# A change to a kernel

A Trainium2 kernel in Tile for eight cores. Each change is traced through the code before it is run; then its result is given, and at the end why.

## The inputs

From the reference program:

~~~python
kernel_name = 'mk_decoder_preln_d1_seqx_r4_e0f460'
~~~

The reference program's inputs, by name, type and shape, before any split over the cores:

~~~text
x: bfloat16 [16, 256, 512]
ctx_2048: bfloat16 [16, 256, 512]
L0_attn_q_w: bfloat16 [512, 512]
L0_attn_q_b: bfloat16 [512]
L0_attn_k_w: bfloat16 [512, 512]
L0_attn_k_b: bfloat16 [512]
L0_attn_v_w: bfloat16 [512, 512]
L0_attn_v_b: bfloat16 [512]
L0_attn_o_w: bfloat16 [512, 512]
L0_attn_o_b: bfloat16 [512]
L0_xattn_ssm_kernel: bfloat16 [32, 512]
L0_xattn_D: bfloat16 [32]
L0_ffn_w_gate_up: bfloat16 [2816, 512]
L0_ffn_w_down: bfloat16 [512, 1408]
~~~

## The kernel

This version passes the check below. Lines that stand in the diff are not repeated here, as marked.

~~~python
import concourse.bass as bass
import concourse.tile as tile
from concourse import mybir
from concourse.masks import make_identity
BF = mybir.dt.bfloat16
F16 = mybir.dt.float16
F32 = mybir.dt.float32
AF = mybir.ActivationFunctionType
OP = mybir.AluOpType
AX = mybir.AxisListType
ALL8 = ("core_a", "core_b", "hbm")
GROUPS = [list(range(8))]
SCALE = 1.0 / 32**0.5
LN_EPS = 1e-5
Q_EPS = 1e-8
QMAX = 127.0
MAGIC32 = 12582912.0
MAGIC16 = 1536.0
KS = 64.0
WS = 64.0
def input_shard_spec():
    return {
        "x": (ALL8, None, None),
        "ctx_2048": (ALL8, None, None),
        "L0_ffn_w_gate_up": (ALL8, None),
        "L0_ffn_w_down": (ALL8, None),
    }
def win(ap, off, dims):
    return bass.AP(ap.tensor, ap.offset + off, [list(ap.ap[0])] + [list(d) for d in dims])
def kernel(tc, ins, outs):
    nc = tc.nc
    V, A, G, T, S = nc.vector, nc.scalar, nc.gpsimd, nc.tensor, nc.sync
    x_d, c_d = ins["x"], ins["ctx_2048"]
    out = outs[0]
    from contextlib import ExitStack
    with ExitStack() as top:
        cp = top.enter_context(tc.sbuf_pool(name="const", bufs=1))
# ... lines 38 to 86 stand in the diff
            r = wk.tile([128, 1], F32, name=name, bufs=4)
            G.tensor_tensor(r[:], ve[:], nhalf[:], OP.pow)
            return r
        def ln_stats(src, nm):
            st = wk.tile([128, 6], F32, name="bst")
            V.bn_stats(st[:], src)
# ... lines 93 to 371 stand in the diff
                for kc in range(4):
                    T.matmul(pg[:], lhsT=xqT[:, kc, :], rhs=W1[:, rr, kc * 352 : kc * 352 + 352], start=(kc == 0), stop=(kc == 3))
# ... lines 374 to 407 stand in the diff
~~~

## The check

Each version is built for the chip and then run in the instruction-level simulator with its race detector on. The run must end, and the outputs must be finite and agree with the reference within bounds. A version can fail by a data race, a semaphore race, a deadlock, NaN or inf, wrong values, a read of memory that it has not written, or a refusal by the build. The simulator fills memory that was never written with NaN and refuses most reads of bytes that still belong to an earlier tile. Tile gives a tile its slot at its first write; tiles of one tag take their slots in the order in which the code first writes them, while other ready work may be reordered; a deadlock over slots is found when the kernel is built. The race detector takes semaphore waits and drains, with what follows from them, as order. Queue order serves between TensorE's matmuls and transposes, except in the row-tile case below; on another engine it does not order a compute instruction's write after an earlier compute instruction's read, whatever the distance. It also counts as data races, when nothing orders them, two engines on one PSUM bank and 32-partition quadrant, reads included; two matmuls from different row tiles of one tiling mode into one bank and quadrant; and two Pool instructions in which different Q7 cores both read or both write the same 16 partitions, the cores being counted from each operand's start partition. A wait on an engine's compute instruction covers its earlier compute instructions. Most reads of SBUF or PSUM bytes last written under another tensor's name are refused, padding included.

## Change 1, to the kernel above

~~~diff
--- before.py
+++ after.py
@@ -38,49 +38,24 @@
         wk = top.enter_context(tc.sbuf_pool(name="work", bufs=2))
         ps = top.enter_context(tc.psum_pool(name="ps", bufs=4))
         dp = top.enter_context(tc.tile_pool(name="dr", bufs=1, space=bass.MemoryType.DRAM))
-        xs = [cp.tile([128, 512], BF, name=f"xs{t}") for t in range(4)]
-        for t in range(4):
-            S.dma_start(out=xs[t][:], in_=x_d[t // 2, (t % 2) * 128 : (t % 2) * 128 + 128, :])
-        kpad = cp.tile([32, 640], F16, name="kpad")
-        kraw = cp.tile([32, 512], BF, name="kraw")
-        dcol = cp.tile([32, 1], F32, name="dcol")
-        A.dma_start(out=kraw[:], in_=ins["L0_xattn_ssm_kernel"][:, :])
-        G.dma_start(out=dcol[:], in_=ins["L0_xattn_D"][:].unsqueeze(1))
-        WT = {n: cp.tile([128, 4, 512], BF, name=f"wt_{n}") for n in "qkvo"}
         W1 = cp.tile([128, 8, 1408], F16, name="W1")
         W2 = cp.tile([128, 8, 704], BF, name="W2")
-        Y8 = cp.tile([128, 2, 2, 64, 64], F16, name="Y8")
+        WTo = cp.tile([128, 4, 512], BF, name="WTo")
         x1 = [cp.tile([128, 512], F32, name=f"x1_{t}") for t in range(4)]
+        mts = [cp.tile([128, 128], BF, name=f"mt{t}") for t in range(4)]
         ident = cp.tile([128, 128], BF, name="ident")
         ident16 = cp.tile([128, 128], F16, name="ident16")
-        make_identity(nc, ident[:])
-        V.tensor_copy(ident16[:], ident[:])
-        mask = cp.tile([128, 128], BF, name="mask")
-        G.memset(mask[:], 0.0)
-        G.affine_select(out=mask[:], in_=mask[:], pattern=[[-1, 128]], compare_op=OP.is_ge,
-                        fill=-1e30, base=0, channel_multiplier=1)
-        maskT = cp.tile([128, 128], BF, name="maskT")
-        G.memset(maskT[:], 0.0)
-        G.affine_select(out=maskT[:], in_=maskT[:], pattern=[[1, 128]], compare_op=OP.is_ge,
-                        fill=-1e30, base=0, channel_multiplier=-1)
-        E0 = cp.tile([128, 128], BF, name="E0")
-        V.memset(E0[:], 0.0)
-        V.memset(E0[0:1, :], 1.0)
+        MB = cp.tile([128, 4, 128], BF, name="MB")
+        MTB = cp.tile([128, 4, 128], BF, name="MTB")
         Egc = cp.tile([128, 4], BF, name="Egc")
         Eg = cp.tile([128, 4, 128], BF, name="Eg")
-        with nc.allow_low_precision("0/1 values"):
-            V.tensor_reduce(out=Egc[:], in_=ident[:].rearrange("p (r g) -> p g r", r=4)[:, 0:4, :],
-                            axis=AX.X, op=OP.add)
-        V.tensor_copy(Eg[:], Egc[:].unsqueeze(2).broadcast_to([128, 4, 128]))
         nhalf = cp.tile([128, 1], F32, name="nhalf")
-        V.memset(nhalf[:], -0.5)
+        m1536 = cp.tile([128, 1], F32, name="m1536")
+        p1536 = cp.tile([128, 1], F32, name="p1536")
         qb = cp.tile([128, 4], BF, name="qb")
         kb = cp.tile([128, 4], BF, name="kb")
-        vbz = cp.tile([128, 4, 128], BF, name="vbz")
-        crow = cp.tile([128, 512], F16, name="crow")
-        obz = cp.tile([128, 512], BF, name="obz")
-        V.memset(vbz[:], 0.0)
-        V.memset(obz[:], 0.0)
+        qbs = cp.tile([128, 4], F32, name="qbs")
+        kbs = cp.tile([128, 4], F32, name="kbs")
         def rstd(mv, name):
             ve = wk.tile([128, 1], F32, name="ve")
             G.tensor_scalar(ve[:], mv[:, 1:2], LN_EPS, None, OP.add)
@@ -93,279 +68,316 @@
             mv = wk.tile([128, 2], F32, name=f"mv{nm}", bufs=4)
             V.bn_aggr(mv[:], st[:])
             return mv, rstd(mv, f"r{nm}")
-        with ExitStack() as att:
-            ap_ = att.enter_context(tc.sbuf_pool(name="att", bufs=1))
-            xT = ap_.tile([128, 4, 512], F16, name="xT")
-            qT = ap_.tile([128, 4, 512], F16, name="qT")
-            kT = ap_.tile([128, 4, 512], F16, name="kT")
-            Vg = ap_.tile([128, 4, 16, 33], F16, name="Vg")
-            kv = [ap_.tile([128, 2, 64, 40], F16, name=f"kv{h}") for h in range(2)]
-            with ExitStack() as early:
-                ep = early.enter_context(tc.sbuf_pool(name="early", bufs=1))
-                wn = {}
-                for n, eng in (("q", S), ("k", A), ("v", S)):
-                    wn[n] = ep.tile([128, 4, 512], BF, name=f"wn_{n}")
-                    eng.dma_start(out=wn[n][:], in_=ins[f"L0_attn_{n}_w"][:, :].rearrange("(m p) d -> p m d", p=128))
-                cx = [ep.tile([128, 512], BF, name=f"cx{t}") for t in range(4)]
-                for t in range(4):
-                    S.dma_start(out=cx[t][:], in_=c_d[t // 2, (t % 2) * 128 : (t % 2) * 128 + 128, :])
-                A.dma_start(out=qb[:], in_=ins["L0_attn_q_b"][:].rearrange("(m p) -> p m", p=128))
-                A.dma_start(out=kb[:], in_=ins["L0_attn_k_b"][:].rearrange("(m p) -> p m", p=128))
-                w1n = [ep.tile([128, 512], BF, name=f"w1n{i}") for i in range(3)]
-                for i, n in enumerate((128, 128, 96)):
-                    S.dma_start(out=w1n[i][0:n, :], in_=ins["L0_ffn_w_gate_up"][i * 128 : i * 128 + n, :])
-                w2n = ep.tile([64, 1408], BF, name="w2n")
-                S.dma_start(out=w2n[:], in_=ins["L0_ffn_w_down"][:, :])
-                wn["o"] = ep.tile([128, 4, 512], BF, name="wn_o")
-                S.dma_start(out=wn["o"][:], in_=ins["L0_attn_o_w"][:, :].rearrange("(m p) d -> p m d", p=128))
-                S.dma_start(out=vbz[:, :, 0:1], in_=ins["L0_attn_v_b"][:].rearrange("(m p) -> p m", p=128).unsqueeze(2))
-                S.dma_start(out=obz[0:1, :], in_=ins["L0_attn_o_b"][:].unsqueeze(0))
-                V.memset(kpad[:, 0:128], 0.0)
-                A.mul(kpad[:, 128:640], kraw[:], 1.0 / KS)
-                V.tensor_tensor(dcol[:], kraw[:, 0:1], dcol[:], OP.add)
-                V.tensor_scalar(kpad[:, 128:129], dcol[:], 1.0 / KS, None, OP.mult)
-                ks = dp.tile([32, 640], F16, name="ks")
-                S.dma_start(out=ks[:, :], in_=kpad[:])
-                def transpose4(src, evac):
-                    p = ps.tile([128, 4, 128], F16, name="m")
-                    for c in range(4):
-                        T.transpose(p[:, c, :], src[:, c * 128 : c * 128 + 128], ident16[:])
-                    evac(p)
-                for t in range(4):
-                    mv, r = ln_stats(xs[t][:], "1")
-                    xn = wk.tile([128, 512], F16, name="xn")
-                    V.tensor_scalar(xn[:], xs[t][:], mv[:, 0:1], r[:], OP.subtract, OP.mult)
-                    transpose4(xn, lambda p: V.tensor_copy(xT[:, :, t * 128 : t * 128 + 128], p[:]))
-                def wtrans(n):
-                    for h in range(2):
-                        p = ps.tile([128, 2, 512], BF, name="m")
-                        for k2 in range(2):
-                            for m in range(4):
-                                kc = h * 2 + k2
-                                T.transpose(p[:, k2, m * 128 : m * 128 + 128], wn[n][:, m, kc * 128 : kc * 128 + 128], ident[:])
-                        (A.copy if h else V.tensor_copy)(WT[n][:, h * 2 : h * 2 + 2, :], p[:])
-                qbs = cp.tile([128, 4], F32, name="qbs")
-                kbs = cp.tile([128, 4], F32, name="kbs")
-                V.tensor_scalar(qbs[:], qb[:], SCALE, None, OP.mult)
-                V.tensor_copy(kbs[:], kb[:])
-                V.memset(Vg[:, :, :, 32:33], 1.0)
-                for n in "qkv":
-                    wtrans(n)
+        def transpose4(src, evac):
+            p = ps.tile([128, 4, 128], F16, name="m")
+            for c in range(4):
+                T.transpose(p[:, c, :], src[:, c * 128 : c * 128 + 128], ident16[:])
+            evac(p)
+        ap_ = top.enter_context(tc.sbuf_pool(name="att", bufs=1))
+        qT = ap_.tile([128, 4, 2, 2, 128], F16, name="qT")
+        kT = ap_.tile([128, 4, 2, 2, 128], F16, name="kT")
+        Vg = ap_.tile([128, 4, 16, 33], F16, name="Vg")
+        kv = [ap_.tile([128, 2, 64, 40], F16, name=f"kv{h}") for h in range(2)]
+        Y8 = [ap_.tile([128, 2, 64, 64], F16, name=f"Y8{h}") for h in range(2)]
+        pp = top.enter_context(tc.sbuf_pool(name="pt", bufs=1))
+        def attention(b, half):
+            t = 2 * b + half
+            mt = mts[t]
+            def masked(sb, M, ng, w):
+                for c in range(4):
+                    for r in range(4):
+                        rs = slice(32 * r, 32 * r + 32)
+                        T.matmul(sb[r][:, :, w - 128 + 32 * c : w - 96 + 32 * c], lhsT=M[rs, c, :],
+                                 rhs=ident[rs, rs].unsqueeze(1).broadcast_to([32, ng, 32]),
+                                 start=(c == 0), stop=False, skip_group_check=True)
+            ng = 2 if half else 4
+            w = 128 * (half + 1)
+            for g0 in range(0, 4, ng):
+                sb = [ps.tile([128, ng, w], F32, name="s") for r in range(4)]
+                masked(sb, MB, ng, w)
+                for gi in range(ng):
+                    for r in range(4):
+                        rs = slice(32 * r, 32 * r + 32)
+                        T.matmul(sb[r][:, gi, :].rearrange("p (a k) -> p a k", k=128), lhsT=qT[rs, g0 + gi, half, b, :],
+                                 rhs=kT[rs, g0 + gi, 0 : half + 1, b, :], start=False, stop=(gi == ng - 1), skip_group_check=True)
+                with nc.allow_low_precision("row max rounded to bf16"):
+                    for r in range(4):
+                        V.tensor_reduce(out=mt[:, 32 * r + g0 : 32 * r + g0 + ng], in_=sb[r][:], axis=AX.X, op=OP.max, negate=True)
+            p = ps.tile([128, 128], BF, name="m")
+            T.transpose(p[:], mt[:], ident[:])
+            mT = pp.tile([128, 128], BF, name="mT", bufs=2)
+            V.tensor_copy(mT[:], p[:])
+            P = []
+            for kt in range(half + 1):
+                sb = [ps.tile([128, 4, 128], F32, name="s") for r in range(4)]
+                if kt == half:
+                    masked(sb, MTB, 4, 128)
+                for g in range(4):
+                    for r in range(4):
+                        rs = slice(32 * r, 32 * r + 32)
+                        T.matmul(sb[r][:, g, :], lhsT=kT[rs, g, kt, b, :], rhs=qT[rs, g, half, b, :],
+                                 start=(g == 0 and kt != half), stop=False, skip_group_check=True)
+                    for r in range(4):
+                        rs = slice(32 * r, 32 * r + 32)
+                        T.matmul(sb[r][:, g, :], lhsT=Eg[rs, g, :], rhs=mT[rs, :], start=False, stop=(g == 3), skip_group_check=True)
+                Pt = pp.tile([128, 16, 128], F16, name="P", bufs=3)
+                for r in range(4):
+                    A.activation(Pt[:].rearrange("p (g r) q -> p r g q", r=4)[:, r], sb[r][:], AF.Exp)
+                P.append(Pt)
+            on = pp.tile([128, 16, 32], F16, name="on", bufs=2)
+            for hh in range(2):
+                p = ps.tile([128, 8, 33], F32, name="m")
+                for h8 in range(8):
+                    h = hh * 8 + h8
+                    for kt in range(half + 1):
+                        T.matmul(p[:, h8, :], lhsT=P[kt][:, h, :], rhs=Vg[:, 2 * b + kt, h, :],
+                                 start=(h8 == 0 and kt == 0), stop=(kt == half), skip_group_check=True)
+                rc = pp.tile([128, 8, 1], F32, name="rc", bufs=2)
+                V.reciprocal(rc[:], p[:, :, 32:33])
+                V.tensor_tensor(on[:, hh * 8 : hh * 8 + 8, :], p[:, :, 0:32], rc[:].broadcast_to([128, 8, 32]), OP.mult)
+            oT = pp.tile([128, 4, 128], F16, name="oT", bufs=2)
+            transpose4(on[:].rearrange("p h d -> p (h d)"), lambda p: A.copy(oT[:], p[:]))
+            p = ps.tile([128, 512], F32, name="m")
+            for kc in range(4):
+                T.matmul(p[:], lhsT=oT[:, kc, :], rhs=WTo[:, kc, :], start=(kc == 0), stop=(kc == 3))
+            V.tensor_tensor(x1[t][:], p[:], x1[t][:], OP.add)
+        with ExitStack() as early:
+            ep = early.enter_context(tc.sbuf_pool(name="early", bufs=1))
+            xs = [ep.tile([128, 512], BF, name=f"xs{t}") for t in range(4)]
+            wn = {}
+            def loadw(n, eng):
+                wn[n] = ep.tile([128, 4, 512], BF, name="wn", bufs=3)
+                eng.dma_start(out=wn[n][:], in_=ins[f"L0_attn_{n}_w"][:, :].rearrange("(m p) d -> p m d", p=128))
+            def loadx(t):
+                S.dma_start(out=xs[t][:], in_=x_d[t // 2, (t % 2) * 128 : (t % 2) * 128 + 128, :])
+            loadx(0)
+            loadw("q", A)
+            loadx(2)
+            loadx(1)
+            loadw("k", S)
+            loadx(3)
+            A.dma_start(out=qb[:], in_=ins["L0_attn_q_b"][:].rearrange("(m p) -> p m", p=128))
+            A.dma_start(out=kb[:], in_=ins["L0_attn_k_b"][:].rearrange("(m p) -> p m", p=128))
+            loadw("v", S)
+            kpad = ep.tile([32, 640], F16, name="kpad")
+            kraw = ep.tile([32, 512], BF, name="kraw")
+            dcol = ep.tile([32, 1], F32, name="dcol")
+            S.dma_start(out=kraw[:], in_=ins["L0_xattn_ssm_kernel"][:, :])
+            G.dma_start(out=dcol[:], in_=ins["L0_xattn_D"][:].unsqueeze(1))
+            cx = [ep.tile([128, 512], BF, name=f"cx{t}") for t in range(4)]
+            for t in (0, 2, 1, 3):
+                S.dma_start(out=cx[t][:], in_=c_d[t // 2, (t % 2) * 128 : (t % 2) * 128 + 128, :])
+            w1n = [ep.tile([128, 512], BF, name=f"w1n{i}") for i in range(3)]
+            for i, n in enumerate((128, 128, 96)):
+                S.dma_start(out=w1n[i][0:n, :], in_=ins["L0_ffn_w_gate_up"][i * 128 : i * 128 + n, :])
+            w2n = ep.tile([64, 1408], BF, name="w2n")
+            S.dma_start(out=w2n[:], in_=ins["L0_ffn_w_down"][:, :])
+            vb = ep.tile([128, 4], BF, name="vb")
+            S.dma_start(out=vb[:], in_=ins["L0_attn_v_b"][:].rearrange("(m p) -> p m", p=128))
+            obB = ep.tile([128, 512], BF, name="obB")
+            S.dma_start(out=obB[:], in_=ins["L0_attn_o_b"][:].unsqueeze(0).broadcast_to([128, 512]))
+            loadw("o", S)
+            V.memset(nhalf[:], -0.5)
+            make_identity(nc, ident[:])
+            V.tensor_copy(ident16[:], ident[:])
+            V.memset(m1536[:], -MAGIC16)
+            V.memset(p1536[:], MAGIC16)
+            V.tensor_scalar(qbs[:], qb[:], SCALE, None, OP.mult)
+            V.tensor_copy(kbs[:], kb[:])
+            V.memset(Vg[:, :, :, 32:33], 1.0)
+            for M, sgn in ((MB, 1), (MTB, -1)):
+                G.memset(M[:], 0.0)
+                for r in range(4):
+                    rs = slice(32 * r, 32 * r + 32)
+                    G.affine_select(out=M[rs], in_=M[rs], pattern=[[-32 * sgn, 4], [sgn, 128]], compare_op=OP.is_ge,
+                                    fill=-1e30, base=0, channel_multiplier=-sgn)
+            with nc.allow_low_precision("0/1 values"):
+                V.tensor_reduce(out=Egc[:], in_=ident[:].rearrange("p (r g) -> p g r", r=4)[:, 0:4, :], axis=AX.X, op=OP.add)
+            V.tensor_copy(Eg[:], Egc[:].unsqueeze(2).broadcast_to([128, 4, 128]))
+            for t in range(4):
+                V.memset(mts[t][:], 0.0)
+            xT = ep.tile([128, 4, 2, 2, 128], F16, name="xT")
+            WT = {n: ep.tile([128, 4, 512], BF, name=f"wt_{n}") for n in "qkv"}
+            WT["o"] = WTo
+            def ln1(t):
+                mv, r = ln_stats(xs[t][:], "1")
+                xn = wk.tile([128, 512], F16, name="xn")
+                V.tensor_scalar(xn[:], xs[t][:], mv[:, 0:1], r[:], OP.subtract, OP.mult)
+                transpose4(xn, lambda p: V.tensor_copy(xT[:, :, t % 2, t // 2, :], p[:]))
+            def wtrans(n):
+                for h in range(2):
+                    p = ps.tile([128, 2, 512], BF, name="m")
+                    for k2 in range(2):
+                        for m in range(4):
+                            kc = h * 2 + k2
+                            T.transpose(p[:, k2, m * 128 : m * 128 + 128], wn[n][:, m, kc * 128 : kc * 128 + 128], ident[:])
+                    (A.copy if h else V.tensor_copy)(WT[n][:, h * 2 : h * 2 + 2, :], p[:])
+            def qk(half):
+                for m in range(4):
+                    p = ps.tile([128, 2, 256], F32, name="m")
+                    for i, n in enumerate("qk"):
+                        for kc in range(4):
+                            T.matmul(p[:, i, :], lhsT=WT[n][:, kc, m * 128 : m * 128 + 128],
+                                     rhs=xT[:, kc, half].rearrange("p b t -> p (b t)"), start=(kc == 0), stop=(kc == 3))
+                    A.activation(qT[:, m, half].rearrange("p b t -> p (b t)"), p[:, 0, :], AF.Identity, bias=qbs[:, m : m + 1], scale=SCALE)
+                    V.tensor_scalar(kT[:, m, half].rearrange("p b t -> p (b t)"), p[:, 1, :], kbs[:, m : m + 1], None, OP.add)
+            def vproj(half):
                 for b in range(2):
-                    sl = slice(b * 256, b * 256 + 256)
-                    for m in range(4):
-                        p = ps.tile([128, 2, 256], F32, name="m")
-                        for i, n in enumerate("qk"):
-                            for kc in range(4):
-                                T.matmul(p[:, i, :], lhsT=WT[n][:, kc, m * 128 : m * 128 + 128], rhs=xT[:, kc, sl],
-                                         start=(kc == 0), stop=(kc == 3))
-                        A.activation(qT[:, m, sl], p[:, 0, :], AF.Identity, bias=qbs[:, m : m + 1], scale=SCALE)
-                        V.tensor_scalar(kT[:, m, sl], p[:, 1, :], kbs[:, m : m + 1], None, OP.add)
-                    for t in (2 * b, 2 * b + 1):
-                        p = ps.tile([128, 512], F32, name="m")
-                        for kc in range(4):
-                            T.matmul(p[:], lhsT=xT[:, kc, t * 128 : t * 128 + 128], rhs=WT["v"][:, kc, :],
-                                     start=(kc == 0), stop=(kc == 3))
-                        A.copy(Vg[:, t, :, 0:32], p[:].rearrange("p (h d) -> p h d", h=16))
-                wtrans("o")
-                p = ps.tile([128, 512], F32, name="m")
-                for kc in range(4):
-                    T.matmul(p[:], lhsT=vbz[:, kc, :], rhs=WT["o"][:, kc, :], start=(kc == 0), stop=(kc == 3))
-                V.tensor_tensor(crow[:], p[:], obz[:], OP.add)
-                w1s = cp.tile([128, 4, 352], F16, name="w1s")
-                w2s = cp.tile([128, 11, 64], BF, name="w2s")
-                def quant_rows(src, n, width, tag, dt, pre):
-                    am = wk.tile([128, 1], F32, name="wam")
-                    V.tensor_reduce(out=am[0:n], in_=src[0:n], axis=AX.X, op=OP.max, apply_absolute_value=True)
-                    sc = wk.tile([128, 1], F32, name="wsc")
-                    V.tensor_scalar(sc[0:n], am[0:n], 1.0 / QMAX, Q_EPS, OP.mult, OP.max)
-                    inv = wk.tile([128, 1], F32, name="winv")
-                    V.reciprocal(inv[0:n], sc[0:n])
-                    f = ep.tile([128, width], F32, name="wf" + tag, bufs=1)
-                    V.tensor_scalar(f[0:n], src[0:n], inv[0:n], QMAX, OP.mult, OP.min)
-                    V.tensor_scalar(f[0:n], f[0:n], -QMAX, MAGIC32, OP.max, OP.add)
-                    q = ep.tile([128, width], dt, name="wq" + tag, bufs=3 if tag == "1" else 1)
-                    if pre != 1.0:
-                        V.tensor_scalar(sc[0:n], sc[0:n], pre, None, OP.mult)
-                    V.tensor_scalar(q[0:n], f[0:n], MAGIC32, sc[0:n], OP.subtract, OP.mult)
-                    return q
-                q1 = [quant_rows(w1n[i], n, 512, "1", F16, WS) for i, n in enumerate((128, 128, 96))]
-                for h in range(2):
-                    p = ps.tile([128, 2, 352], F16, name="m")
-                    for k2 in range(2):
-                        kc = 2 * h + k2
-                        for i, n in enumerate((128, 128, 96)):
-                            T.transpose(p[:, k2, i * 128 : i * 128 + n], q1[i][0:n, kc * 128 : kc * 128 + 128], ident16[0:n, 0:n])
-                    A.copy(w1s[:, 2 * h : 2 * h + 2, :], p[:])
-                q2 = quant_rows(w2n, 64, 1408, "2", BF, 1.0)
-                p = ps.tile([128, 11, 64], BF, name="m")
-                for i in range(11):
-                    T.transpose(p[:, i, :], q2[0:64, i * 128 : i * 128 + 128], ident[0:64, 0:64])
-                A.copy(w2s[:], p[:])
-                with tc.collective(replica_groups=GROUPS, shared_outs=[W1[:], W2[:]], sems=2) as cc:
-                    s1, s2 = cc.sems
-                    n1 = cc.remote_dma_broadcast_einops(W1[:], w1s[:].rearrange("p a b -> p (a b)"), remote_sem=s1, repeat="R p f -> S p R f")
-                    n2 = cc.remote_dma_broadcast_einops(W2[:], w2s[:].rearrange("p a b -> p (a b)"), remote_sem=s2, repeat="R p f -> S p R f")
-                    cc.wait_inc(s1, n1, acquire=[W1[:]])
-                    cc.wait_inc(s2, n2, acquire=[W2[:]])
-                for half in range(2):
-                    for b in range(2):
-                        t = b * 2 + half
-                        KX = ep.tile([128, 64, 12], F16, name="KX", bufs=2)
-                        def evac(p):
-                            v = p[:].rearrange("p c (h i) -> p (c h) i", i=8)
-                            A.copy(KX[:, :, 0:8], v)
-                            V.tensor_copy(KX[:, :, 8:12], v[:, :, 0:4])
-                        cf = ep.tile([128, 4, 128], F16, name="cf", bufs=2)
-                        V.tensor_copy(cf[:], win(cx[t][:], 127, [(128, 4), (-1, 128)]))
-                        transpose4(cf[:].rearrange("p a b -> p (a b)"), evac)
-                        k0 = KX[:]
-                        V.tensor_tensor(
-                            kv[half][:, b].rearrange("p n (d i) -> p n d i", i=8),
-                            win(k0, 0, [(12, 64), (0, 5), (1, 8)]),
-                            win(k0, 0, [(12, 64), (1, 5), (1, 8)]),
-                            OP.mult,
-                        )
-            pp = att.enter_context(tc.sbuf_pool(name="pt", bufs=1, reuse_waits="tile"))
-            for b in range(2):
-                o = b * 256
-                mt = pp.tile([128, 2, 128], BF, name="mt", bufs=2)
-                V.memset(mt[:], 0.0)
-                sets = [(0, 0, 4), (1, 0, 2), (1, 2, 2)]
-                for qt, g0, ng in sets:
-                    w = 128 * (qt + 1)
-                    sb = [ps.tile([128, ng, w], F32, name="s") for r in range(4)]
-                    for r in range(4):
-                        T.matmul(sb[r][:, :, w - 128 : w], lhsT=ident[:], rhs=mask[:].unsqueeze(1).broadcast_to([128, ng, 128]),
-                                 start=True, stop=False, skip_group_check=True)
-                    for gi in range(ng):
-                        for r in range(4):
-                            rs = slice(32 * r, 32 * r + 32)
-                            T.matmul(sb[r][:, gi, :], lhsT=qT[rs, g0 + gi, o + qt * 128 : o + qt * 128 + 128],
-                                     rhs=kT[rs, g0 + gi, o : o + w], start=False, stop=(gi == ng - 1), skip_group_check=True)
-                    with nc.allow_low_precision("row max rounded to bf16"):
-                        for r in range(4):
-                            V.tensor_reduce(out=mt[:, qt, 32 * r + g0 : 32 * r + g0 + ng], in_=sb[r][:], axis=AX.X, op=OP.max, negate=True)
-                mT = pp.tile([128, 2, 128], BF, name="mT", bufs=2)
-                p = ps.tile([128, 2, 128], BF, name="m")
-                for qt in range(2):
-                    T.transpose(p[:, qt, :], mt[:, qt, :], ident[:])
-                V.tensor_copy(mT[:], p[:])
-                mTf = mT[:].rearrange("p a q -> p (a q)")
-                P0 = pp.tile([128, 16, 256], F16, name="P0", bufs=2)
-                P1 = pp.tile([128, 16, 128], F16, name="P1", bufs=2)
-                for kt, g0, ng in [(0, 0, 2), (0, 2, 2), (1, 0, 4)]:
-                    w = 256 - 128 * kt
-                    sb = [ps.tile([128, ng, w], F32, name="s") for r in range(4)]
-                    for r in range(4):
-                        T.matmul(sb[r][:, :, 0:128], lhsT=ident[:], rhs=maskT[:].unsqueeze(1).broadcast_to([128, ng, 128]),
-                                 start=True, stop=False, skip_group_check=True)
-                    for gi in range(ng):
-                        g = g0 + gi
-                        for r in range(4):
-                            rs = slice(32 * r, 32 * r + 32)
-                            T.matmul(sb[r][:, gi, :], lhsT=kT[rs, g, o + kt * 128 : o + kt * 128 + 128],
-                                     rhs=qT[rs, g, o + 256 - w : o + 256], start=False, stop=False, skip_group_check=True)
-                        for r in range(4):
-                            rs = slice(32 * r, 32 * r + 32)
-                            T.matmul(sb[r][:, gi, :], lhsT=Eg[rs, g, :], rhs=mTf[rs, 256 - w : 256],
-                                     start=False, stop=(gi == ng - 1), skip_group_check=True)
-                    Pt = P1 if kt else P0
-                    for r in range(4):
-                        dst = Pt[:].rearrange("p (g r) q -> p g r q", r=4)[:, g0 : g0 + ng, r, :]
-                        A.activation(dst, sb[r][:], AF.Exp)
-                for qt in range(2):
-                    t = 2 * b + qt
-                    on = pp.tile([128, 16, 32], F16, name="on", bufs=2)
-                    for hh in range(2):
-                        p = ps.tile([128, 8, 33], F32, name="m")
-                        for h8 in range(8):
-                            h = hh * 8 + h8
-                            if qt == 0:
-                                T.matmul(p[:, h8, :], lhsT=P0[:, h, 0:128], rhs=Vg[:, 2 * b, h, :], start=(h8 == 0), stop=True, skip_group_check=True)
-                            else:
-                                T.matmul(p[:, h8, :], lhsT=P0[:, h, 128:256], rhs=Vg[:, 2 * b, h, :], start=(h8 == 0), stop=False, skip_group_check=True)
-                                T.matmul(p[:, h8, :], lhsT=P1[:, h, :], rhs=Vg[:, 2 * b + 1, h, :], start=False, stop=True, skip_group_check=True)
-                        rc = pp.tile([128, 8, 1], F32, name="rc", bufs=2)
-                        V.reciprocal(rc[:], p[:, :, 32:33])
-                        V.tensor_tensor(on[:, hh * 8 : hh * 8 + 8, :], p[:, :, 0:32], rc[:].broadcast_to([128, 8, 32]), OP.mult)
-                    oT = pp.tile([128, 4, 128], F16, name="oT", bufs=2)
-                    transpose4(on[:].rearrange("p h d -> p (h d)"), lambda p: A.copy(oT[:], p[:]))
+                    t = 2 * b + half
                     p = ps.tile([128, 512], F32, name="m")
                     for kc in range(4):
-                        T.matmul(p[:], lhsT=oT[:, kc, :], rhs=WT["o"][:, kc, :], start=(kc == 0), stop=False)
-                    T.matmul(p[:], lhsT=E0[:], rhs=crow[:], start=False, stop=True)
-                    V.tensor_tensor(x1[t][:], p[:], xs[t][:], OP.add)
+                        T.matmul(p[:], lhsT=xT[:, kc, half, b, :], rhs=WT["v"][:, kc, :], start=(kc == 0), stop=(kc == 3))
+                    A.copy(Vg[:, t, :, 0:32], p[:].rearrange("p (h d) -> p h d", h=16))
+            ln1(0)
+            ln1(2)
+            wtrans("q")
+            wtrans("k")
+            qk(0)
+            wtrans("v")
+            vproj(0)
+            ln1(1)
+            ln1(3)
+            G.memset(kpad[:, 0:128], 0.0)
+            A.mul(kpad[:, 128:640], kraw[:], 1.0 / KS)
+            V.tensor_tensor(dcol[:], kraw[:, 0:1], dcol[:], OP.add)
+            V.tensor_scalar(kpad[:, 128:129], dcol[:], 1.0 / KS, None, OP.mult)
+            ks = dp.tile([32, 640], F16, name="ks")
+            S.dma_start(out=ks[:, :], in_=kpad[:])
+            wtrans("o")
+            vbB = ep.tile([128, 4, 128], BF, name="vbB")
+            V.tensor_copy(vbB[:], vb[:].unsqueeze(2).broadcast_to([128, 4, 128]))
+            p = ps.tile([128, 512], F32, name="m")
+            for kc in range(4):
+                T.matmul(p[:], lhsT=vbB[:, kc, :], rhs=WTo[:, kc, :], start=(kc == 0), stop=(kc == 3))
+            crow = ep.tile([128, 512], F32, name="crow")
+            V.tensor_tensor(crow[:], p[:], obB[:], OP.add)
+            for t in (0, 2, 1, 3):
+                G.tensor_tensor(x1[t][:], xs[t][:], crow[:], OP.add)
+            attention(0, 0)
+            attention(1, 0)
+            qk(1)
+            vproj(1)
+            def ctx(half):
+                for b in range(2):
+                    t = b * 2 + half
+                    KX = ep.tile([128, 64, 12], F16, name="KX", bufs=2)
+                    def evac(p):
+                        v = p[:].rearrange("p c (h i) -> p (c h) i", i=8)
+                        A.copy(KX[:, :, 0:8], v)
+                        G.tensor_copy(KX[:, :, 8:12], KX[:, :, 0:4])
+                    cf = ep.tile([128, 4, 128], F16, name="cf", bufs=2)
+                    G.tensor_copy(cf[:], win(cx[t][:], 127, [(128, 4), (-1, 128)]))
+                    transpose4(cf[:].rearrange("p a b -> p (a b)"), evac)
+                    k0 = KX[:]
+                    V.tensor_tensor(
+                        kv[half][:, b].rearrange("p n (d i) -> p n d i", i=8),
+                        win(k0, 0, [(12, 64), (0, 5), (1, 8)]),
+                        win(k0, 0, [(12, 64), (1, 5), (1, 8)]),
+                        OP.mult,
+                    )
+            ctx(0)
+            w1s = ep.tile([128, 4, 352], F16, name="w1s")
+            w2s = ep.tile([128, 11, 64], BF, name="w2s")
+            def quant_rows(src, n, width, tag, dt, pre):
+                am = wk.tile([128, 1], F32, name="wam")
+                V.tensor_reduce(out=am[0:n], in_=src[0:n], axis=AX.X, op=OP.max, apply_absolute_value=True)
+                sc = wk.tile([128, 1], F32, name="wsc")
+                V.tensor_scalar(sc[0:n], am[0:n], 1.0 / QMAX, Q_EPS, OP.mult, OP.max)
+                inv = wk.tile([128, 1], F32, name="winv")
+                V.reciprocal(inv[0:n], sc[0:n])
+                f = ep.tile([128, width], F32, name="wf" + tag, bufs=1)
+                G.tensor_scalar(f[0:n], src[0:n], inv[0:n], QMAX, OP.mult, OP.min)
+                G.tensor_scalar(f[0:n], f[0:n], -QMAX, MAGIC32, OP.max, OP.add)
+                q = ep.tile([128, width], dt, name="wq" + tag, bufs=3 if tag == "1" else 1)
+                if pre != 1.0:
+                    V.tensor_scalar(sc[0:n], sc[0:n], pre, None, OP.mult)
+                G.tensor_scalar(q[0:n], f[0:n], MAGIC32, sc[0:n], OP.subtract, OP.mult)
+                return q
+            q1 = [quant_rows(w1n[i], n, 512, "1", F16, WS) for i, n in enumerate((128, 128, 96))]
+            for h in range(2):
+                p = ps.tile([128, 2, 352], F16, name="m")
+                for k2 in range(2):
+                    kc = 2 * h + k2
+                    for i, n in enumerate((128, 128, 96)):
+                        T.transpose(p[:, k2, i * 128 : i * 128 + n], q1[i][0:n, kc * 128 : kc * 128 + 128], ident16[0:n, 0:n])
+                A.copy(w1s[:, 2 * h : 2 * h + 2, :], p[:])
+            q2 = quant_rows(w2n, 64, 1408, "2", BF, 1.0)
+            p = ps.tile([128, 11, 64], BF, name="m")
+            for i in range(11):
+                T.transpose(p[:, i, :], q2[0:64, i * 128 : i * 128 + 128], ident[0:64, 0:64])
+            A.copy(w2s[:], p[:])
+            with tc.collective(replica_groups=GROUPS, shared_outs=[W1[:], W2[:]], sems=2) as cc:
+                s1, s2 = cc.sems
+                n1 = cc.remote_dma_broadcast_einops(W1[:], w1s[:].rearrange("p a b -> p (a b)"), remote_sem=s1, repeat="R p f -> S p R f")
+                n2 = cc.remote_dma_broadcast_einops(W2[:], w2s[:].rearrange("p a b -> p (a b)"), remote_sem=s2, repeat="R p f -> S p R f")
+                cc.wait_inc(s1, n1, acquire=[W1[:]])
+                cc.wait_inc(s2, n2, acquire=[W2[:]])
+            ctx(1)
+        xp = top.enter_context(tc.sbuf_pool(name="xat", bufs=2, reuse_waits="tile"))
+        fp = top.enter_context(tc.sbuf_pool(name="ffn", bufs=2, reuse_waits="tile"))
+        def conv(half):
             for c in range(4):
-                half = c // 2
-                Tt = ap_.tile([128, 8, 512], F16, name="Tt", bufs=2)
+                Tt = xp.tile([128, 4, 512], F16, name="Tt", bufs=2)
                 k0 = ks[:, :]
-                S.dma_start(out=Tt[:], in_=bass.AP(k0.tensor, k0.offset + c * 8 * 640 + 1, [[1, 128], [640, 8], [1, 512]]))
-                for hh in range(8):
-                    h16 = (c % 2) * 8 + hh
+                S.dma_start(out=Tt[:], in_=bass.AP(k0.tensor, k0.offset + (half * 16 + c * 4) * 640 + 1, [[1, 128], [640, 4], [1, 512]]))
+                for hh in range(4):
+                    h16 = c * 4 + hh
                     p = ps.tile([128, 4, 2, 40], F32, name="m")
                     for d in range(4):
                         T.matmul(p[:, d:4, :, :], lhsT=Tt[:, hh, d * 128 : d * 128 + 128],
                                  rhs=kv[half][:].rearrange("p b (c h) e -> p h c b e", c=4)[:, h16, 0 : 4 - d],
                                  start=(d == 0), stop=(d == 3))
-                    A.copy(Y8[:, :, half].rearrange("p b (c h) e -> p h c b e", c=4)[:, h16, :, :, 0:40], p[:])
-                if c % 2:
-                    for b in range(2):
-                        y = Y8[:, b, half]
-                        for d in (1, 2, 3):
-                            ro, ri = (8 - d) * 8, d * 8
-                            G.tensor_copy(y[:, :, ro + d : ro + 8], y[:, :, ri : ri + 8 - d])
-                            G.tensor_copy(y[:, :, ro : ro + d], y[:, :, ri + 8 - d : ri + 8])
-        xp = top.enter_context(tc.sbuf_pool(name="xat", bufs=2, reuse_waits="tile"))
-        for t in range(4):
+                    A.copy(Y8[half][:].rearrange("p b (c h) e -> p h c b e", c=4)[:, h16, :, :, 0:40], p[:])
+            for b in range(2):
+                y = Y8[half][:, b]
+                for d in (1, 2, 3):
+                    ro, ri = (8 - d) * 8, d * 8
+                    G.tensor_copy(y[:, :, ro + d : ro + 8], y[:, :, ri : ri + 8 - d])
+                    G.tensor_copy(y[:, :, ro : ro + d], y[:, :, ri + 8 - d : ri + 8])
+        def xattn(t):
             b, half = t // 2, t % 2
             mv, r = ln_stats(x1[t][:], "2")
             xn = wk.tile([128, 512], F16, name="xn")
             V.tensor_scalar(xn[:], x1[t][:], mv[:, 0:1], r[:], OP.subtract, OP.mult)
-            p = ps.tile([128, 4, 128], F16, name="m")
-            for c in range(4):
-                T.transpose(p[:, c, :], xn[:, c * 128 : c * 128 + 128], ident16[:])
             QX = xp.tile([128, 64, 16], F16, name="QX")
-            v = p[:].rearrange("p c (h i) -> p (c h) i", i=8)
-            A.copy(QX[:, :, 0:8], v)
-            V.tensor_copy(QX[:, :, 8:15], v[:, :, 0:7])
+            def evac(p):
+                v = p[:].rearrange("p c (h i) -> p (c h) i", i=8)
+                A.copy(QX[:, :, 0:8], v)
+                V.tensor_copy(QX[:, :, 8:15], v[:, :, 0:7])
+            transpose4(xn, evac)
             P8 = xp.tile([128, 64, 8, 8], F16, name="P8")
-            V.tensor_tensor(P8[:], Y8[:, b, half].rearrange("p n (d j) -> p n d j", j=8),
+            V.tensor_tensor(P8[:], Y8[half][:, b].rearrange("p n (d j) -> p n d j", j=8),
                             win(QX[:], 0, [(16, 64), (1, 8), (1, 8)]), OP.mult)
-            P4 = xp.tile([128, 64, 4, 8], F16, name="P4")
-            V.tensor_tensor(P4[:], P8[:, :, 0:4, :], P8[:, :, 4:8, :], OP.add)
-            P2 = xp.tile([128, 2, 64, 8], F16, name="P2")
-            V.tensor_tensor(P2[:].rearrange("p d n j -> p n d j"), P4[:, :, 0:2, :], P4[:, :, 2:4, :], OP.add)
+            V.tensor_tensor(P8[:, :, 0:4, :], P8[:, :, 0:4, :], P8[:, :, 4:8, :], OP.add)
+            V.tensor_tensor(P8[:, :, 0:2, :], P8[:, :, 0:2, :], P8[:, :, 2:4, :], OP.add)
             p = ps.tile([128, 512], F32, name="m")
-            P2f = P2[:].rearrange("p d n j -> p d (n j)")
             for lc in range(4):
                 for d in range(2):
-                    T.matmul(p[:, lc * 128 : lc * 128 + 128], lhsT=P2f[:, d, lc * 128 : lc * 128 + 128], rhs=ident16[:],
+                    T.matmul(p[:, lc * 128 : lc * 128 + 128], lhsT=P8[:, lc * 16 : lc * 16 + 16, d, :], rhs=ident16[:],
                              start=(lc == 0 and d == 0), stop=(d == 1), skip_group_check=True)
             V.scalar_tensor_tensor(x1[t][:], p[:], KS, x1[t][:], OP.mult, OP.add)
-        fp = top.enter_context(tc.sbuf_pool(name="ffn", bufs=2, reuse_waits="tile"))
-        every = fp.tile([128, 4, 8, 512], BF, name="every", bufs=1)
-        for t in range(4):
+        def ffn(t):
             b, half = t // 2, t % 2
             mv, r = ln_stats(x1[t][:], "3")
             xf = fp.tile([128, 512], F32, name="xf")
-            V.tensor_scalar(xf[:], x1[t][:], mv[:, 0:1], r[:], OP.subtract, OP.mult)
+            V.tensor_scalar(xf[:], x1[t][:], mv[:, 0:1], None, OP.subtract)
             am = fp.tile([128, 1], F32, name="am")
             V.tensor_reduce(out=am[:], in_=xf[:], axis=AX.X, op=OP.max, apply_absolute_value=True)
+            V.tensor_tensor(am[:], am[:], r[:], OP.mult)
             sx = fp.tile([128, 1], F32, name="sx")
             V.tensor_scalar(sx[:], am[:], 1.0 / QMAX, Q_EPS, OP.mult, OP.max)
             inv = fp.tile([128, 1], F32, name="inv")
             V.reciprocal(inv[:], sx[:])
-            V.tensor_scalar(sx[:], sx[:], 1.0 / WS, None, OP.mult)
-            V.tensor_scalar(xf[:], xf[:], inv[:], QMAX, OP.mult, OP.min)
+            V.tensor_tensor(inv[:], inv[:], r[:], OP.mult)
+            sw = fp.tile([128, 1], F32, name="sw")
+            V.tensor_scalar(sw[:], sx[:], 1.0 / WS, None, OP.mult)
             xq = fp.tile([128, 512], F16, name="xq")
-            V.tensor_scalar(xq[:], xf[:], -QMAX, MAGIC16, OP.max, OP.add)
-            p = ps.tile([128, 4, 128], F16, name="m")
-            for c in range(4):
-                T.transpose(p[:, c, :], xq[:, c * 128 : c * 128 + 128], ident16[:])
-            xqT = fp.tile([128, 4, 128], BF, name="xqT")
-            V.tensor_scalar(xqT[:], p[:], -MAGIC16, None, OP.add)
+            V.tensor_scalar(xq[:], xf[:], inv[:], MAGIC16, OP.mult, OP.add)
+            V.tensor_scalar(xq[:], xq[:], MAGIC16 + QMAX, MAGIC16 - QMAX, OP.min, OP.max)
+            xqT = fp.tile([128, 4, 128], F16, name="xqT")
+            transpose4(xq, lambda p: A.activation(xqT[:], p[:], AF.Identity, bias=m1536[:]))
             h = fp.tile([128, 4, 352], F32, name="h")
+            hm4 = fp.tile([128, 4], F32, name="hm4")
             for rr in range(4):
                 pg = ps.tile([128, 352], F32, name="s")
                 pu = ps.tile([128, 352], F32, name="s")
@@ -374,34 +386,50 @@
                 for kc in range(4):
                     T.matmul(pu[:], lhsT=xqT[:, kc, :], rhs=W1[:, rr + 4, kc * 352 : kc * 352 + 352], start=(kc == 0), stop=(kc == 3))
                 sg = fp.tile([128, 352], F32, name="sg", bufs=2)
-                A.activation(sg[:], pg[:], AF.Silu, scale=sx[:])
+                A.activation(sg[:], pg[:], AF.Silu, scale=sw[:])
                 V.tensor_tensor(h[:, rr, :], pu[:], sg[:], OP.mult)
+                V.tensor_reduce(out=hm4[:, rr : rr + 1], in_=h[:, rr, :], axis=AX.X, op=OP.max, apply_absolute_value=True)
             hf = h[:].rearrange("p r n -> p (r n)")
             hm = fp.tile([128, 1], F32, name="hm")
-            V.tensor_reduce(out=hm[:], in_=hf, axis=AX.X, op=OP.max, apply_absolute_value=True)
+            V.tensor_reduce(out=hm[:], in_=hm4[:], axis=AX.X, op=OP.max)
             sh = fp.tile([128, 1], F32, name="sh")
-            V.tensor_scalar(sh[:], hm[:], sx[:], 1.0 / QMAX, OP.mult, OP.mult)
+            V.tensor_scalar(sh[:], hm[:], sw[:], 1.0 / QMAX, OP.mult, OP.mult)
             V.tensor_scalar(sh[:], sh[:], Q_EPS, None, OP.max)
             ih = fp.tile([128, 1], F32, name="ih")
             V.reciprocal(ih[:], sh[:])
-            V.tensor_tensor(ih[:], ih[:], sx[:], OP.mult)
-            V.tensor_scalar(hf, hf, ih[:], QMAX, OP.mult, OP.min)
+            V.tensor_tensor(ih[:], ih[:], sw[:], OP.mult)
             hq = fp.tile([128, 1408], F16, name="hq")
-            V.tensor_scalar(hq[:], hf, -QMAX, MAGIC16, OP.max, OP.add)
+            A.activation(hq[:], hf, AF.Identity, bias=p1536[:], scale=ih[:])
+            V.tensor_scalar(hq[:], hq[:], MAGIC16 + QMAX, MAGIC16 - QMAX, OP.min, OP.max)
             hT = fp.tile([128, 11, 128], BF, name="hT")
             for i0, ni in ((0, 6), (6, 5)):
                 p = ps.tile([128, ni, 128], F16, name="m")
                 for i in range(ni):
                     T.transpose(p[:, i, :], hq[:, (i0 + i) * 128 : (i0 + i) * 128 + 128], ident16[:])
-                V.tensor_scalar(hT[:, i0 : i0 + ni, :], p[:], -MAGIC16, None, OP.add)
+                if i0:
+                    V.tensor_scalar(hT[:, i0 : i0 + ni, :], p[:], -MAGIC16, None, OP.add)
+                else:
+                    A.activation(hT[:, i0 : i0 + ni, :], p[:], AF.Identity, bias=m1536[:])
             p = ps.tile([128, 512], F32, name="m")
             for i in range(11):
                 T.matmul(p[:].rearrange("p (r c) -> p r c", r=8), lhsT=hT[:, i, :], rhs=W2[:, :, i * 64 : i * 64 + 64], start=(i == 0), stop=(i == 10))
             fin = fp.tile([128, 512], BF, name="fin", bufs=2)
             V.scalar_tensor_tensor(fin[:], p[:], sh[:], x1[t][:], OP.mult, OP.add)
-            ev = every[:, t]
-            with tc.collective(replica_groups=GROUPS, shared_outs=[ev], sems=1) as cc:
+            every = dp.tile([128, 8, 512], BF, name=f"every{t}")
+            with tc.collective(replica_groups=GROUPS, shared_outs=[every[:, :, :]], sems=1) as cc:
                 (rv,) = cc.sems
-                n = cc.remote_dma_broadcast_einops(ev, fin[:], remote_sem=rv, repeat="R p f -> S p R f")
-                cc.wait_inc(rv, n, acquire=[ev])
-            S.dma_start(out=out[:, :, :].rearrange("(r b) (h p) d -> b h p r d", b=2, p=128)[b, half], in_=ev)
+                n = cc.remote_dma_broadcast_einops(every[:, :, :], fin[:], remote_sem=rv, repeat="R p f -> S p R f")
+                cc.wait_inc(rv, n, acquire=[every[:, :, :]])
+            S.dma_start(out=out[:, :, :].rearrange("(r b) (h p) d -> b h p r d", b=2, p=128)[b, half], in_=every[:, :, :])
+        conv(0)
+        attention(0, 1)
+        attention(1, 1)
+        xattn(0)
+        xattn(2)
+        conv(1)
+        ffn(0)
+        xattn(1)
+        ffn(2)
+        xattn(3)
+        ffn(1)
+        ffn(3)
~~~

### Trace

1. Hunks in order.
 - Constants: `xs`, `kpad`, `WT` q/k/v, `Y8`, `crow` leave the const pool. `mts`, `MB`, `MTB`, `WTo`, `m1536`, `p1536` enter it.
 - Body: `transpose4` moves out of `early` and `attention(b, half)` becomes a function; `att` and `pt` stay open to the end. `qT`/`kT` become `[128,4,2,2,128]`. The mask is built by 32-row matmuls. `wn` is one tag with `bufs=3`. The bias row goes into `x1` on Pool. Some quantisation and context copies move to Pool. `w1s`/`w2s` move to `early`.
 - Tail: `conv(half)` uses a four-head `Tt`, `xattn` folds in place in `P8`, and `ffn` clamps after rounding.
 - Last hunk: `hm4`, `hq` on ScalarE, `every{t}` as a DRAM tile, a new call order.

2. Space while `early` is open, in bytes per partition.
 - Const: 22528 + 11264 + 4096 + 8192 + 1024 + 512 + 2048 + 1024, plus eight small tiles at 32 = 50944.
 - Work: xn 2048 and small tiles 1088 = 3136.
 - Att: 4096 + 4096 + 4224 + 20480 + 32768 = 65664.
 - Pt: 512 + 12288 + 2048 + 64 + 2048 = 16960.
 - Early: xs 4096, wn 12288, kpad/kraw/dcol 2336, cx 4096, w1n 3072, w2n 2816, vb 32, obB 1024, xT 4096, WT 12288, vbB 1024, crow 2048, KX 3072, cf 2048, w1s 2816, w2s 1408, wf 7680, wq 5888 = 72128.
 - The total is 208832. The Trainium skill's SBUF page leaves about 208 KiB, so about 4000 remain. After `early`, xat (28672) and ffn (36096) take 64768, which is less than 72128. It fits, if narrowly.

3. PSUM: tags `m` and `s`, four banks each, make eight. `sb` is `[128,4,128]` or `[128,2,256]` F32, both 2048 bytes, one bank. `p` for `[128,11,64]` BF is 1408 bytes. No tile crosses a bank.

4. Does `masked` clear another group's bits? For r=0, c=0 has `start=True` and writes columns 0..31 of every group; the bank's bits clear. c=1 writes 32..63 on clear bits and so overwrites; c=3 fills 96..127. With half=1, w=256, the mask fills 128..255 and columns 0..127 stay clear. The QK matmul with `start=False` then overwrites 0..127 and adds on 128..255. That is the intended mixture, and no stale value is added.

5. Do different row tiles meet in one bank? `masked`, QK and the `Eg` matmul all use partitions `rs` of r and write `sb[r]`, so each bank sees one row tile. A bank's next user takes its slot after the `tensor_reduce` or `Exp` that read it, and that read waited for the matmuls. The row tiles remain apart.

6. Mask values. `affine_select` on `M[rs]` evaluates sgn*(j - 32c - p) with p counted inside the slice. For MB, entry (p, c, j) is 0 where j >= 32c+p. With `ident[rs, rs]` the output at row j, column 32c+k is M[k, c, j], which is 0 where query >= key. MTB has the sign reversed: row is key, column is query, 0 where query >= key. For half=1, kt=0 there is no mask and `start=(g == 0 and kt != half)` clears the bank at g=0; g=1..3 overwrite on clear bits. The triangles are the required ones.

7. Row maxima: `mts[t]` is zeroed, then columns 32r+g0.. receive -max. Transposed, row 32r+g holds head 4g+r, and `Eg[p,g]` is 1 where p%32==g. `Pt` head (g r) agrees. All columns are written before the transpose, so no NaN enters.

8. Pool instructions with different cores: `G.memset(M[:])` has core 2 on partitions 32..47, while `affine_select` of `M[32:64]` has core 0 there. The GPSIMD page says program order does not order the cores. Those two share bytes, so Tile's RAW edge asks for a wait. What of `G.memset(MTB)` behind the MB selects? It writes other bytes in the same partitions, with cores that differ. If the check's rule goes by partitions alone, no data edge orders that pair, nor `G.tensor_tensor(x1...)` behind the last select. If it goes by memory touched, there is no conflict. The check's text goes by the partitions; whether Tile orders such a pair is not printed, so it stays the main doubt.

9. `wn` slots: q, k, v take three; `loadw("o", S)` waits for the transposes of q. Those need `ident` and the ACT-queue load, neither of which comes later on the Sync queue. No cycle. `P` with three buffers: attention(0,1) takes the third and then attention(0,0)'s slot, free after its AV matmuls. Likewise for (1,1). No slot cycle is seen.

10. Bias path: `vbB` repeats vb over 128 columns, so each output row is vb·Wo. `crow` adds `obB`, and `x1 = xs + crow` is written on Pool from SBUF only. `attention` then adds the projection in place. The sum equals the old one, with `x1` written before its read.

11. Context: `KX[:, :, 8:12]` copies from `KX[:, :, 0:4]` after the ScalarE copy, in SBUF, which Pool can reach. Twelve of twelve columns are written. In `conv`, half=1, c=3 reads kernels 28..31 and heads 12..15. Y8 gets blocks 0..4 from the matmuls and 5..7 from the Pool copies. `QX` is read up to index 7+7=14, the last written.

12. `P8` fold: output and first input are the identical pattern and the second input is disjoint, 0:4 with 4:8 and then 0:2 with 2:4. `lhsT=P8[:, lc*16:..., d, :]` is 16×8=128 columns, partition from dim 0. It matches the old `(n j)` order. A two-dimensional stationary pattern is representable per the SBUF page's 4-D tensor layout.

13. FFN: `xf*inv + 1536` lands in F16, whose spacing there is 1, so it rounds; clamping to 1409..1663 follows. `inv` carries r, and `am` was multiplied by r, so the scale is the same. `hq` uses pointer scale and bias on ScalarE, both fp32. `hm4` is filled for rr 0..3 before `hm` reads it. Values hold within rounding.

14. Collectives: `w1s` and `w2s` are remote sources whose pool closes. Their release must follow the sends, which Tile tracks as accessors. `every{t}` is a fresh DRAM tile per t, acquired under `rv` before the output DMA. The hang page speaks of remote DMAs into HBM as a known form; whether the builder accepts a DRAM `shared_outs` is not printed. No transposing DMA runs.

15. Weighing: no certain fault found. The doubts, ranked, are Pool core ownership in step 8 (a data race), the DRAM broadcast target, and the margin of about 4000 bytes. The riskiest access is the 32-row mask matmul sharing banks with QK, closed by `start=(c == 0)` and by `sb[r]` belonging to row tile r alone. The forecast is that the version passes.

Verdict before the run: it passes the check (chance of passing: 66 in 100).

### Result

The version was refused by the build.

~~~text
AssertionError: matmul: the stationary operand (lhsT) lowers to [[4096, 128], [64, 16], [1, 8]], which must be a [K, M] pattern with exactly one free dimension (got 3 dims including the partition dim); slice or rearrange lhsT so its free dims merge (the compiler back end: "RHS AP can only have one free dimension")
~~~

## Trying a fix

The message names a stationary operand of 128 partitions whose free part is [64, 16], [1, 8]. That is `lhsT=P8[:, lc * 16 : lc * 16 + 16, d, :]` in `xattn`. `P8` is `[128, 64, 8, 8]`, so a partition row has 4096 elements, a step of n is 64, and j has 8 elements at step 1. The dims would merge only if the step of n were 8. Change 1 caused this by folding the second sum into `P8` and dropping `P2`, whose `(n j)` was contiguous. Step 12 wrongly judged the two dims representable. The repair must supply 128 columns at one step. Writing only the last sum to a dense `P2` does so and keeps the first in-place fold. The other printed `lhsT` slices, `M[rs, c, :]`, `kT`, `qT`, `xT`, `P[kt]` and `vbB` among them, have one free dim.

~~~diff
--- before.py
+++ after.py
@@ -350,9 +350,11 @@
                             win(QX[:], 0, [(16, 64), (1, 8), (1, 8)]), OP.mult)
             V.tensor_tensor(P8[:, :, 0:4, :], P8[:, :, 0:4, :], P8[:, :, 4:8, :], OP.add)
-            V.tensor_tensor(P8[:, :, 0:2, :], P8[:, :, 0:2, :], P8[:, :, 2:4, :], OP.add)
+            P2 = xp.tile([128, 2, 64, 8], F16, name="P2")
+            V.tensor_tensor(P2[:].rearrange("p d n j -> p n d j"), P8[:, :, 0:2, :], P8[:, :, 2:4, :], OP.add)
+            P2f = P2[:].rearrange("p d n j -> p d (n j)")
             p = ps.tile([128, 512], F32, name="m")
             for lc in range(4):
                 for d in range(2):
-                    T.matmul(p[:, lc * 128 : lc * 128 + 128], lhsT=P8[:, lc * 16 : lc * 16 + 16, d, :], rhs=ident16[:],
+                    T.matmul(p[:, lc * 128 : lc * 128 + 128], lhsT=P2f[:, d, lc * 128 : lc * 128 + 128], rhs=ident16[:],
                              start=(lc == 0 and d == 0), stop=(d == 1), skip_group_check=True)
             V.scalar_tensor_tensor(x1[t][:], p[:], KS, x1[t][:], OP.mult, OP.add)
~~~

`P2f[:, d, ...]` lowers to one free dim of 128 elements at step 1, in the old order. `P2` adds 2 x 2048 bytes, so xat and ffn together take 68864, still below the 72128 of `early`. The build stopped before `ffn`, so the DRAM `every` may still be refused. The larger hidden risk is the Pool work on full partitions beside `affine_select` on `M[rs]`, which uses other cores on the same partitions. Chance of passing: 50 in 100.

The patched version passed the check.

The pass confirms that the dense `P2f` slices are accepted and that xat and ffn with `P2` still fit. The patch is a single hunk, and the patched version was not run on a chip. The patch cures the fault for the check. It gives up the second in-place fold and takes 4096 more bytes per partition. A `P8` laid out as `[128, 8, 64, 8]`, with `d` outside `n`, would also merge `(n j)`; no run tested it.

## Why change 1 failed

The rule is the message's own: a matmul's stationary operand must be `[K, M]` with exactly one free dimension. Two free dims of more than one element each count as one only where the outer step equals the inner step times the inner count. Before the change, the staging tile `P2`, read through `P2f`, kept `(n j)` contiguous for each `d`, and that layout protected the matmul.

On a chip. The build refuses this version, so no program exists and nothing reaches a chip.

The trace in hindsight. Step 12 reached the deciding line and closed it wrongly: "A two-dimensional stationary pattern is representable per the SBUF page's 4-D tensor layout." Being encodable was taken as being legal for `lhsT`. Counting 16×8=128 columns checked the size, not the number of free dims. The removed lines `P2f = P2[:].rearrange("p d n j -> p d (n j)")` and `lhsT=P2f[:, d, ...]` showed a tile laid out so that `(n j)` merged.

The Pool doubt of step 8 and the DRAM `shared_outs` of step 14 are not faults under this check: the patched version keeps both and passes. The recount of step 2 gives the same 208832 bytes and about 4000 left.

To carry over. When a change gives a matmul's `lhsT` a new tile or slice, outside `perf_mode=DoubleRow`, write out its [step, count] pairs: the free dims must merge into one, so among those of more than one element each outer step must equal the next inner step times that inner dim's count.
